# A change to a kernel

A Trainium2 kernel in raw Bass. Each change is traced through the code before it is run; then its result is given, and at the end why.

## The inputs

The reference program's inputs, by name, type and shape:

~~~text
x: float32 [4, 512, 128]
ctx_768: float32 [4, 32, 96]
L0_xattn_Wq: float32 [128, 128]
L0_xattn_bq: float32 [128]
L0_xattn_Wk: float32 [96, 128]
L0_xattn_bk: float32 [128]
L0_xattn_Wv: float32 [96, 128]
L0_xattn_bv: float32 [128]
L0_ffn_Wg: float32 [128, 8]
L0_ffn_alpha: float32 [8]
L0_ffn_ln_w: float32 [8, 128]
L0_ffn_ln_b: float32 [8, 128]
L0_ffn_fc1_w: float32 [8, 128, 512]
L0_ffn_fc1_b: float32 [8, 512]
L0_ffn_fc2_w: float32 [8, 512, 128]
L0_ffn_fc2_b: float32 [8, 128]
L1_xattn_Wq: float32 [128, 128]
L1_xattn_bq: float32 [128]
L1_xattn_Wk: float32 [96, 128]
L1_xattn_bk: float32 [128]
L1_xattn_Wv: float32 [96, 128]
L1_xattn_bv: float32 [128]
L1_xattn_Wo: float32 [128, 128]
L1_xattn_bo: float32 [128]
L1_ffn_rw1: float32 [128, 128]
L1_ffn_rb1: float32 [128]
L1_ffn_rw2: float32 [128, 8]
L1_ffn_rb2: float32 [8]
L1_ffn_we1: float32 [8, 128, 512]
L1_ffn_be1: float32 [8, 512]
L1_ffn_we2: float32 [8, 512, 128]
L1_ffn_be2: float32 [8, 128]
~~~

## The kernel

This version passes the check below. Parts that the changes do not touch are left out, as marked.

~~~python
from contextlib import ExitStack
import concourse.bass as bass
from concourse import mybir
F32 = mybir.dt.float32
BF16 = mybir.dt.bfloat16
I32 = mybir.dt.int32
U32 = mybir.dt.uint32
ALU = mybir.AluOpType
ACT = mybir.ActivationFunctionType
AX = mybir.AxisListType
P = 128
BATCHES, SEQ, D = 4, 512, 128
TB = SEQ // P
NT = BATCHES * TB
TOKENS = BATCHES * SEQ
KEYS, CTX = 32, 96
HEADS = 16
HD = D // HEADS
GROUP = P // KEYS
E, F = 8, 512
FC = F // P
TOP = 2
EPS = 1e-5
CLAMP = 10000.0
BIG = 3.4e38
REGION = TOKENS + P
PAD_ROW = E * REGION
FFN_TILES = (TOP * TOKENS + E * (P - 1)) // P
MAP = FFN_TILES + 1
W_ROW = D + 4
AT_DEST, AT_GATE = D, D + 1
NOWHERE = 1 << 20
UNROLL = 4
LOOPS = (FFN_TILES - 2) // UNROLL
assert FFN_TILES == 39 and LOOPS == 9
R_B1, R_LNW = {0: 0, 1: E * FC}, 2 * E * FC
R_LNB = R_LNW + E
R_RB1 = R_LNB + E
R_BV = R_RB1 + 1
R_BQ, R_BK = {1: R_BV + 1}, {1: R_BV + 2}
N_SMALL = R_BV + 3
R_BK[0], R_BQ[0] = N_SMALL, N_SMALL + 1
N_FIRST = 2
AT_B1, AT_B2, AT_NORM = F, F + FC, F + FC + D
W_TABLE = [AT_NORM + 2, AT_NORM]
STAGED = 4
def one(i):
    return bass.ds(i, 1)
def reached(j, n):
    return not isinstance(j, int) or j >= n
def build(nc, a, out, sent, contrib):
    with ExitStack() as ctx:
        def sb(name, shape, dt=F32):
            return ctx.enter_context(nc.sbuf_tensor(name, shape, dt))
        sems = {}
        def sem(name):
            if name not in sems:
                sems[name] = ctx.enter_context(nc.semaphore(name))
            return sems[name]
        bank = [ctx.enter_context(nc.psum_tensor(f"bank{i}", [P, 512], F32)) for i in range(8)]
        x_sb = sb("x_sb", [P, NT, D])
# ... lines 62 to 118 left out
        shift_r = sb("shift_r", [P, BATCHES, TB])
        z_r = sb("z_r", [P, 2, TB, D])
        zT_r = sb("zT_r", [P, SEQ])
        hidT = sb("hidT", [P, SEQ])
        logit = sb("logit", [P, TB, E])
# ... lines 124 to 140 left out
        alpha_of = sb("alpha_of", [P, TOP, TB])
        row = sb("row", [P, NT, TOP, W_ROW])
        count = sb("count", [P, E])
        pad_at = sb("pad_at", [P, E], I32)
# ... lines 145 to 180 left out
        SCALE = [float(D) ** -0.5, float(HD) ** -0.5]
        N_SMALL_DMAS = 10
        W3, W9, V5, = 2, 8, 8
        W1, W2, W4, W5, W6 = 2, 2, 5, 2, 8
        V1, V2, V3, V4, W7, W8 = 2, 3, 4, 8, 6, 6
        LOGITS = (6, 7)
        WEIGHED = (7, 1)
        block = ctx.enter_context(nc.Block())
        def steps(*stages):
            for step in range(BATCHES + max(lag for _, lag in stages)):
                for stage, lag in stages:
                    if 0 <= step - lag < BATCHES:
                        stage(step - lag)
        def nth(l, b):
            return l * BATCHES + b + 1
        def loads_before(l, u):
            return l * len(range(u, FFN_TILES, UNROLL))
        def vec(ap):
            return ap.rearrange("(o n) -> o n", o=1)
# ... lines 200 to 240 left out
                def load(i, c):
                    j = UNROLL * i + c
                    if reached(j, UNROLL):
                        sp.wait_ge(sem("x_turned"), before + j - UNROLL + 1)
                        sp.wait_ge(sem("meta_ready"), before + j - UNROLL + 1)
                    r = sp.value_load(row_base[0:1, one(j)], min_val=0, max_val=PAD_ROW)
                    sp.dma_start(xs[:, c % UNROLL, :], sent[l][bass.ds(r, P), :]).then_inc(sem(f"xs_loaded_{c % UNROLL}"), 16)
# ... lines 248 to 260 left out
                sp.wait_ge(sem("added"), nth(1, b))
# ... lines 262 to 264 left out
        def _(pool):
            g = nc.gpsimd
            def power_a(order, n0, n1):
                pool.wait_ge(sem("var_ready_a"), order)
                g.tensor_tensor(rstd[:, n0:n1], var_eps[:, n0:n1], minus_half[:, 0:n1 - n0], ALU.pow).then_inc(sem("rstd_ready_a"), 1)
            def power_r(l, b):
                k = TOP if l == 0 else 1
                pool.wait_ge(sem("var_ready_r"), nth(l, b))
                g.tensor_tensor(rstd_r[:, b, 0:k, :], var_r[:, b, 0:k, :], minus_half[:, 0:k * TB].rearrange("p (k t) -> p k t", k=k),
                                ALU.pow).then_inc(sem("rstd_ready_r"), 1)
# ... lines 275 to 286 left out
            g.memset(zero_i[:, :], 0)
            g.memset(row[:, :, :, D:], 0.0)
            g.memset(v_head[:, :, :, :], 0.0).then_inc(sem("v_cleared"), 1)
            g.memset(pad_tile[:, :], 0.0).then_inc(sem("const_step"), 1)
# ... lines 291 to 299 left out
            for k in range(TOP):
                g.iota(row[:, :, k, AT_DEST:AT_DEST + 1].bitcast(I32), pattern=[[P, NT], [0, 1]], base=k * TOKENS,
                       channel_multiplier=1)
            g.affine_select(out=head_mask[:, :], in_=head_mask[:, :], compare_op=ALU.is_ge, fill=0.0, base=0,
# ... lines 304 to 315 left out
            def scatter_ffn(l):
# ... lines 317 to 325 left out
                def send(i, c):
# ... lines 327 to 330 left out
                    pool.indirect_dma_start(
                        out=contrib[l], out_offset=bass.IndirectOffsetOnAxis(ap=meta[:, s, 0:1].bitcast(I32), axis=0),
                        in_=y_out[:, s, :], in_offset=None, bounds_check=last_place, oob_is_err=False)\
                        .then_inc(sem(f"y_sent_{s}"), 16)
                def body(i, c):
                    j = UNROLL * i + c
                    if not isinstance(j, int) or j + 1 < FFN_TILES:
                        copy_meta(i, c + 1)
                    send(i, c - 1)
# ... lines 340 to 348 left out
            def scatter_rows(l, b, t0, t1):
                pool.wait_ge(sem("slots_ready"), nth(l, b))
                pool.wait_ge(sem("rows_copied"), nth(l, b))
                pool.wait_ge(sem("rows_gated"), nth(l, b))
                for t in range(t0, t1):
                    for k in range(TOP):
                        pool.indirect_dma_start(
                            out=sent[l], out_offset=bass.IndirectOffsetOnAxis(ap=slot[:, b, k, t:t + 1], axis=0),
                            in_=row[:, TB * b + t, k, :], in_offset=None).then_inc(sem("rows_sent"), 16)
            def sum_back(l, b):
                pool.wait_ge(sem(f"back_{b}"), 16 * TOP * (l + 1))
                g.tensor_tensor(back[:, b, 0, :, :], back[:, b, 0, :, :], back[:, b, 1, :, :], ALU.add).then_inc(sem("back_summed"), 1)
            SPLIT = (TB - 1, TB // 2)
# ... lines 362 to 379 left out
        def _(pe):
            mm = nc.tensor.matmul
            def warm_up(n, dst):
                for _ in range(n):
                    mm(dst[:, :].rearrange("p (o q) -> p o q", o=4), nothing[:, :], nothing[:, :].unsqueeze(1).broadcast_to([P, 4, P]),
                       start=True, stop=True)
            def meanwhile(n, dst, lag):
                return (lambda b: warm_up(n, dst), lag)
            def keys(l, dst):
                mm(dst[:, 0:P], wk[l][:, :], ctxT[:, :], start=True, stop=True).then_inc(sem("k_ready"), 1)
            def values(l, dst):
                mm(dst[:, :].rearrange("p (b d) -> p b d", b=BATCHES), ones_f[0:1, :],
                   bias_row[0:1, l:l + 1, :].broadcast_to([1, BATCHES, D]), start=True, stop=False)
                for b in range(BATCHES):
                    m = mm(dst[:, D * b:D * (b + 1)], ctxT4[:, b, :, :].rearrange("c g k -> c (g k)"),
                           wv[l][:, :], start=False, stop=(b == BATCHES - 1))
                m.then_inc(sem("v_ready"), 1)
# ... lines 397 to 411 left out
            def turn(n, l, b, src, dst):
                pe.wait_ge(sem(f"z_ready_{n}"), nth(l, b))
                for t in range(TB):
                    m = nc.tensor.transpose(dst[:, P * t:P * (t + 1)], src[:, t, :], ident[:, :])
                m.then_inc(sem(f"z_turned_{n}"), 1)
            def turn_a0(b):
                turn("a", 0, b, z_a, bank[0])
            def project_q0(b):
                pe.wait_ge(sem("zT_copied_a"), nth(0, b))
                mm(bank[1][:, :], wq[0][:, :], zT_a[:, :], start=True, stop=True).then_inc(sem("q_done"), 1)
            def scores0(b):
                pe.wait_ge(sem("qT_copied"), nth(0, b))
                pe.wait_ge(sem("kT_ready"), 1)
                for t in range(TB):
                    m = mm(bank[2][:, KEYS * t:KEYS * (t + 1)], qT[:, b % 2, P * t:P * (t + 1)], kT[:, 0, KEYS * b:KEYS * (b + 1)],
                           start=True, stop=True)
                m.then_inc(sem("scores_done0"), 1)
            def turn_probs0(b):
                if b == 0:
                    pe.wait_ge(sem("v_wide_ready"), 1)
                pe.wait_ge(sem("probs_ready0"), b + 1)
                nc.tensor.transpose(bank[3][:, 0:P], shifted[:, :, :].rearrange("p t k -> p (t k)"), ident[:, :])\
                    .then_inc(sem("probs_turned0"), 1)
            def attend0(b):
                pe.wait_ge(sem("probsT_copied0"), b + 1)
                mm(bank[4][:, :], probsT[:, :], v_wide[:, b, :, :].rearrange("p t d -> p (t d)"), start=True, stop=True)\
                    .then_inc(sem("att_done"), 1)
            def turn_r(l, b):
                turn("r", l, b, z_r[:, b % 2, :, :], bank[5])
            def logits(l, b):
                pe.wait_ge(sem("zT_copied_r"), nth(l, b))
                if l == 0:
                    pe.wait_ge(sem("router_loaded0"), 16 * 2)
                feat, w = zT_r, wg
                if l == 1:
                    pe.wait_ge(sem("router_silu"), b + 1)
                    feat, w = hidT, rw2
                for t in range(TB):
                    m = mm(bank[LOGITS[l]][:, E * t:E * (t + 1)], feat[:, P * t:P * (t + 1)], w[:, :], start=True, stop=True)
                m.then_inc(sem("logits_done"), 1)
            def hidden1(b):
                pe.wait_ge(sem("zT_copied_r"), nth(1, b))
                mm(bank[0][:, :], rw1[:, :], zT_r[:, :], start=True, stop=True).then_inc(sem("router_hidden"), 1)
            def rank(l, b):
                pe.wait_ge(sem("picked_ready"), nth(l, b))
                pe.wait_ge(sem("consts_ready"), 1)
                rank = bank[6][:, 64:64 + TB * E]
                chosen = picked[:, :, :].rearrange("p t e -> p (t e)")
                mm(rank, earlier[:, :], chosen, start=True, stop=False)
                for s in range(1, TB):
                    mm(rank[:, E * s:], ones_b[:, :], chosen[:, 0:E * (TB - s)], start=False, stop=False)
                mm(rank.rearrange("p (t e) -> p t e", e=E), ones_b[:, :], picked_before[:, :].unsqueeze(1).broadcast_to([P, TB, E]),
                   start=False, stop=True).then_inc(sem("rank_done"), 1)
            def count_experts(l):
                pe.wait_ge(sem("picked_summed"), nth(l, BATCHES - 1))
                pe.wait_ge(sem("rank_read"), nth(l, BATCHES - 1))
                mm(bank[6][:, 0:E], ones_b[:, :], picked_before[:, :], start=True, stop=True).then_inc(sem("counts_done"), 1)
# ... lines 469 to 476 left out
            def finish_preparing():
                values(1, bank[0])
                for n in range(BATCHES):
                    m = mm(bank[1][0:1, D * n:D * (n + 1)], v_mean[:, n:n + 1], wo[:, :], start=True, stop=True)
                m.then_inc(sem("even_row_done"), 1)
            def ffn(l):
                before = l * FFN_TILES
                def turn_rows(i, c):
                    j, s = UNROLL * i + c, c % UNROLL
                    pe.wait_ge(sem(f"xs_loaded_{s}"), 16 * (loads_before(l, s) + i + c // UNROLL + 1))
                    if reached(j, 2):
                        pe.wait_ge(sem("xT_ready"), before + j - 1)
                    nc.tensor.transpose(bank[c % 2][:, 0:P], xs[:, s, 0:D], ident[:, :]).then_inc(sem("x_turned"), 1)
                def up(i, c):
                    j, h = UNROLL * i + c, c % 2
                    pe.wait_ge(sem("xT_ready"), before + j + 1)
                    pe.wait_ge(sem("staged"), before + j + 1)
                    if reached(j, 2):
                        pe.wait_ge(sem("hid_biased"), before + j - 1)
                    for f in range(FC):
                        m = mm(bank[2 + h][:, P * f:P * (f + 1)], staged[:, c % STAGED, P * f:P * (f + 1)], xT[:, h, :],
                               start=True, stop=True)
                    m.then_inc(sem("up_done"), 1)
                def down(i, c):
                    j, h = UNROLL * i + c, c % 2
                    e = pe.value_load(expert[0:1, one(j)], min_val=0, max_val=E - 1)
                    pe.wait_ge(sem("hid_ready"), before + j + 1)
                    if reached(j, 2):
                        pe.wait_ge(sem("y_biased"), before + j - 1)
                    for f in range(FC):
                        m = mm(bank[4 + h][:, 0:D], hid[:, h, P * f:P * (f + 1)],
                               w2[l][:, one(e), f, :].rearrange("p o d -> p (o d)"), start=(f == 0), stop=(f == FC - 1))
                    m.then_inc(sem("down_done"), 1)
                def body(i, c):
                    j = UNROLL * i + c
                    if not isinstance(j, int) or j + 1 < FFN_TILES:
                        turn_rows(i, c + 1)
                    if not isinstance(j, int) or j < FFN_TILES:
                        up(i, c)
                    if reached(j, 1):
                        down(i, c - 1)
                turn_rows(0, 0)
                for j in range(UNROLL + 1):
                    body(0, j)
                with pe.Fori(1, LOOPS) as i:
                    for c in range(1, UNROLL + 1):
                        body(i, c)
                for j in range(UNROLL * LOOPS + 1, FFN_TILES + 1):
                    body(LOOPS, j - UNROLL * LOOPS)
            def turn_a1(b):
                turn("a", 1, b, z_a, bank[0])
            def project_q1(b):
                pe.wait_ge(sem("zT_copied_a"), nth(1, b))
                mm(bank[0][:, :], wq[1][:, :], zT_a[:, :], start=True, stop=True).then_inc(sem("q_done"), 1)
# ... lines 531 to 538 left out
            def turn_probs1(n):
                pe.wait_ge(sem("exp_done1"), n + 1)
                for c in range(TB):
                    m = nc.tensor.transpose(bank[4 + n % 2][:, P * c:P * (c + 1)],
                                            sc[:, n % 2, GROUP * c:GROUP * (c + 1), :].rearrange("p h k -> p (h k)"), ident[:, :])
                m.then_inc(sem("p_turned1"), 1)
# ... lines 545 to 553 left out
            def turn_att1(b):
                pe.wait_ge(sem("att_ready1"), TB * (b + 1))
                if b >= 1:
                    pe.wait_ge(sem("attT_copied1"), b)
                for t in range(TB):
                    m = nc.tensor.transpose(bank[6][:, P * t:P * (t + 1)], att[:, b % 2, t, :], ident[:, :])
                m.then_inc(sem("att_turned1"), 1)
            def attention1():
                pe.wait_ge(sem("v_head_ready"), 2)
                turn_a1(0)
                warm_up(W3, bank[2])
                project_q1(0)
                warm_up(W3, bank[2])
                scores1(0)
                scores1(1)
                warm_up(W9, bank[7])
                for n in range(NT):
                    b, t = divmod(n, TB)
                    if n + 2 < NT:
                        scores1(n + 2)
                    else:
                        pe.wait_ge(sem("nan_seen"), n + 1)
                        warm_up(W8, bank[2 + n % 2])
                    if n >= 1:
                        weigh(n - 1)
                    if t == 0 and b + 1 < BATCHES:
                        turn_a1(b + 1)
                    if t == 1 and b + 1 < BATCHES:
                        project_q1(b + 1)
                    turn_probs1(n)
                    if t == 2 and b >= 1:
                        turn_att1(b - 1)
                pe.wait_ge(sem("nan_seen"), NT)
                mm(bank[0][:, 0:NT], ones_f[:, :], nan_seen[:, :], start=True, stop=True).then_inc(sem("nan_summed"), 1)
                weigh(NT - 1)
                warm_up(W7, bank[2])
                output1(0)
                turn_att1(BATCHES - 1)
            def output1(b):
                pe.wait_ge(sem("out_bias_ready"), 1)
                pe.wait_ge(sem("att_kept1"), b + 1)
                out = bank[4 - b % 2]
                mm(out[:, :].rearrange("p (t d) -> p t d", t=TB), ones_f[0:1, :], out_bias[0:1, b:b + 1, :].broadcast_to([1, TB, D]),
                   start=True, stop=False)
                for t in range(TB):
                    m = mm(out[:, D * t:D * (t + 1)], attT[:, b, t, :], wo[:, :], start=False, stop=(t == TB - 1))
                m.then_inc(sem("att_done"), 1)
            setup()
            idle = bank[7]
            steps((turn_probs0, 1), meanwhile(W2, idle, 1), (attend0, 1), (lambda b: turn_r(0, b), 2), (lambda b: logits(0, b), 2),
                  meanwhile(W1, idle, 2), (turn_a0, 0), (project_q0, 0), meanwhile(W4, idle, 2),
                  (lambda b: rank(0, b), 2), meanwhile(W5, idle, 0), (scores0, 0), (prepare, 1), meanwhile(W6, idle, 1))
            count_experts(0)
            finish_preparing()
            pe.wait_ge(sem("v_head_ready"), 2)
            pe.wait_ge(sem("even_row_ready"), 1)
            pe.wait_ge(sem("w2_loaded0"), 16 * 2)
            warm_up(14, bank[2])
            ffn(0)
            pe.wait_ge(sem("back_summed"), 1)
            warm_up(10, bank[2])
            attention1()
            pe.wait_ge(sem("router_loaded1"), 16 * 3)
            idle = bank[2]
            warm_up(V5, idle)
            steps((lambda b: turn_r(1, b), 1), meanwhile(V1, idle, 1), (hidden1, 1), meanwhile(V2, idle, 1), (lambda b: logits(1, b), 1),
                  (lambda b: output1(b + 1) if b + 1 < BATCHES else None, 0), meanwhile(V3, idle, 1), (lambda b: rank(1, b), 1), meanwhile(V4, idle, 1))
            count_experts(1)
            pe.wait_ge(sem("w2_loaded1"), 16 * 2)
            pe.wait_ge(sem("map_ready"), 2)
            warm_up(14, bank[2])
            ffn(1)
        @block.scalar
        def _(act):
            s = nc.scalar
            first = [(R_BK[0], 1, vec(a["L0_xattn_bk"])), (R_BQ[0], 1, vec(a["L0_xattn_bq"]))]
            for r, n, src in first:
                act.dma_start(first_rows[r - R_BK[0]:r - R_BK[0] + n, :], src).then_inc(sem("first_loaded"), 16)
            act.dma_start(bias_row[0:1, 0, :], vec(a["L0_xattn_bv"])).then_inc(sem("first_loaded"), 16)
            act.wait_ge(sem("ident_ready"), 1)
            s.activation(act_start[:, :], ident[:, 0:1], ACT.Exp)
            def normalise_a0(b):
                act.wait_ge(sem("shift_ready_a"), 1 if b == 0 else 2)
                for t in range(TB):
                    n = TB * b + t
                    m = s.activation(z_a[:, t, :], x_sb[:, n, :], ACT.Identity, scale=rstd[:, n:n + 1], bias=shift_a[:, n:n + 1])
                m.then_inc(sem("z_ready_a"), 1)
            def spread_v_wide(b):
                if b > 0:
                    return
                act.wait_ge(sem("v_cleared"), 1)
                act.wait_ge(sem("v_ready"), 1)
                for r in range(GROUP):
                    p = slice(KEYS * r, KEYS * (r + 1))
                    m = s.copy(v_wide[p, :, r, :], bank[3][p, :].rearrange("p (b d) -> p b d", b=BATCHES))
                m.then_inc(sem("v_wide_ready"), 1)
            def spread_v_head():
                act.wait_ge(sem("v_cleared"), 2)
                act.wait_ge(sem("v_ready"), 2)
                for r in range(GROUP):
                    p = slice(KEYS * r, KEYS * (r + 1))
                    m = s.copy(v_head[p, :, r::GROUP, 0:HD], bank[0][p, :].rearrange("p (b h d) -> p b h d", b=BATCHES, d=HD)[:, :, r::GROUP, :])
                m.then_inc(sem("v_head_ready"), 1)
            def copy_zT(n, l, b, dst, src):
                act.wait_ge(sem(f"z_turned_{n}"), nth(l, b))
                s.copy(dst[:, :], src[:, :]).then_inc(sem(f"zT_copied_{n}"), 1)
            def add_bq(l, b):
                act.wait_ge(sem("q_done"), nth(l, b))
                s.activation(qT[:, b % 2, :], bank[1 - l][:, :], ACT.Identity, bias=col[:, R_BQ[l]:R_BQ[l] + 1]).then_inc(sem("qT_copied"), 1)
            def exp0(b):
                act.wait_ge(sem("shifted0"), b + 1)
                s.activation(shifted[:, :, :], shifted[:, :, :], ACT.Exp).then_inc(sem("exp_done0"), 1)
            def copy_probsT0(b):
                act.wait_ge(sem("probs_turned0"), b + 1)
                s.copy(probsT[:, :], bank[3][:, 0:P]).then_inc(sem("probsT_copied0"), 1)
            def copy_rows(l, b):
                act.wait_ge(sem("z_ready_r"), nth(l, b))
                for t in range(TB):
                    n = TB * b + t
                    if l == 0:
                        m = s.activation(row[:, n, :, 0:D], x_sb[:, n:n + 1, :].broadcast_to([P, TOP, D]), ACT.Identity,
                                         bias=shift_r[:, b, t:t + 1], scale=rstd_r[:, b, 1, t:t + 1])
                    else:
                        m = s.copy(row[:, n, :, 0:D], z_r[:, b % 2, t:t + 1, :].broadcast_to([P, TOP, D]))
                m.then_inc(sem("rows_copied"), 1)
            def silu1(b):
                act.wait_ge(sem("router_hidden"), b + 1)
                s.activation(hidT[:, :], bank[0][:, :], ACT.Silu, bias=col[:, R_RB1:R_RB1 + 1]).then_inc(sem("router_silu"), 1)
            def ratio_of(l, b):
                act.wait_ge(sem("gap_ready"), nth(l, b))
                s.activation(ratio[:, :], gap[:, :], ACT.Exp).then_inc(sem("ratio_ready"), 1)
            def ffn(l):
                before = l * FFN_TILES
                func = [ACT.Gelu_apprx_tanh, ACT.Silu][l]
                def copy_xT(i, c):
                    j, h = UNROLL * i + c, c % 2
                    act.wait_ge(sem("x_turned"), before + j + 1)
                    if reached(j, 2):
                        act.wait_ge(sem("up_done"), before + j - 1)
                    if l == 0:
                        act.wait_ge(sem("staged"), before + j + 1)
                        m = s.activation(xT[:, h, :], bank[h][:, 0:P], ACT.Identity, scale=staged[:, c % STAGED, AT_NORM:AT_NORM + 1],
                                         bias=staged[:, c % STAGED, AT_NORM + 1:AT_NORM + 2])
                    else:
                        m = s.copy(xT[:, h, :], bank[h][:, 0:P])
                    m.then_inc(sem("xT_ready"), 1)
                def activate(i, c):
                    j, h = UNROLL * i + c, c % 2
                    act.wait_ge(sem("hid_biased"), before + j + 1)
                    s.activation(hid[:, h, :], hid[:, h, :], func).then_inc(sem("hid_ready"), 1)
                def apply_gate(i, c):
                    j, q = UNROLL * i + c, c % UNROLL
                    act.wait_ge(sem("y_biased"), before + j + 1)
                    act.wait_ge(sem("meta_ready"), before + j + 1)
                    if reached(j, UNROLL):
                        act.wait_ge(sem(f"y_sent_{q}"), 16 * (loads_before(l, q) + i + c // UNROLL))
                    s.activation(y_out[:, q, :], y_raw[:, c % 2, :], ACT.Copy, scale=meta[:, q, 1:2]).then_inc(sem("y_gated"), 1)
                def body(i, c):
                    j = UNROLL * i + c
                    if not isinstance(j, int) or j + 1 < FFN_TILES:
                        copy_xT(i, c + 1)
                    if not isinstance(j, int) or j < FFN_TILES:
                        activate(i, c)
                    if reached(j, 1):
                        apply_gate(i, c - 1)
                copy_xT(0, 0)
                for j in range(UNROLL + 1):
                    body(0, j)
                with act.Fori(1, LOOPS) as i:
                    for c in range(1, UNROLL + 1):
                        body(i, c)
                for j in range(UNROLL * LOOPS + 1, FFN_TILES + 1):
                    body(LOOPS, j - UNROLL * LOOPS)
            def load_back(l):
                for u in range(UNROLL):
                    act.wait_ge(sem(f"y_sent_{u}"), 16 * loads_before(l + 1, u))
                for b in range(BATCHES):
                    src = contrib[l][TOKENS + b * SEQ:TOKENS + (b + 1) * SEQ, :]
                    act.dma_start(back[:, b, 1, :, :], src.rearrange("(t p) d -> p t d", p=P)).then_inc(sem(f"back_{b}"), 16)
            def find_nan(n):
                act.wait_ge(sem("clipped1"), n + 1)
                if n >= 2:
                    act.wait_ge(sem("nan_seen"), n - 1)
                s.activation(nan_junk[:, n % 2, :], bank[2 + n % 2][:, :], ACT.Tanh, accum_out=nan_seen[:, n:n + 1])\
                    .then_inc(sem("nan_seen"), 1)
            def copy_pT(n):
                act.wait_ge(sem("p_turned1"), n + 1)
                s.copy(pT[:, n % 2, :], bank[4 + n % 2][:, :]).then_inc(sem("pT_copied1"), 1)
            def copy_attT(b):
                act.wait_ge(sem("att_turned1"), b + 1)
                s.copy(attT[:, b, :, :].rearrange("p t q -> p (t q)"), bank[6][:, :]).then_inc(sem("attT_copied1"), 1)
            def attention1():
                copy_zT("a", 1, 0, zT_a, bank[0])
                add_bq(1, 0)
                for n in range(NT):
                    b, t = divmod(n, TB)
                    find_nan(n)
                    if n >= 1:
                        copy_pT(n - 1)
                    act.wait_ge(sem("shift_done1"), n + 1)
                    s.activation(sc[:, n % 2, :, :], sc[:, n % 2, :, :], ACT.Exp).then_inc(sem("exp_done1"), 1)
                    if t == 0 and b + 1 < BATCHES:
                        copy_zT("a", 1, b + 1, zT_a, bank[0])
                    if t == 1 and b + 1 < BATCHES:
                        add_bq(1, b + 1)
                    if t == 3 and b >= 1:
                        copy_attT(b - 1)
                copy_pT(NT - 1)
                copy_attT(BATCHES - 1)
            act.wait_ge(sem("cols_ready"), 1)
            normalise_a0(0)
            steps((copy_probsT0, 1), (lambda b: copy_zT("r", 0, b, zT_r, bank[5]), 2), (lambda b: copy_zT("a", 0, b, zT_a, bank[0]), 0),
                  (lambda b: copy_rows(0, b), 2), (lambda b: add_bq(0, b), 0), (spread_v_wide, 0),
                  (lambda b: ratio_of(0, b), 2), (exp0, 0), (lambda b: normalise_a0(b + 1) if b + 1 < BATCHES else None, 0))
            spread_v_head()
            ffn(0)
            load_back(0)
            attention1()
            steps((lambda b: copy_zT("r", 1, b, zT_r, bank[5]), 1), (silu1, 1), (lambda b: copy_rows(1, b), 1),
                  (lambda b: ratio_of(1, b), 1))
            ffn(1)
            load_back(1)
        @block.vector
        def _(dve):
            v = nc.vector
            dve_steps = [0]
            def then_wait(m):
                dve_steps[0] += 1
                m.then_inc(sem("dve_step"), 1)
                dve.wait_ge(sem("dve_step"), dve_steps[0])
            def per_tile(ap, n):
                return ap.unsqueeze(2).broadcast_to([P, TB, n])
            def stats_a(l, n0, n1):
                for n in range(n0, n1):
                    m = v.bn_stats(bn[:, n, :], x_sb[:, n, :])
                then_wait(m)
                for n in range(n0, n1):
                    m = v.bn_aggr(mv[:, n, :], bn[:, n, :])
                then_wait(m)
                v.tensor_scalar(var_eps[:, n0:n1], mv[:, n0:n1, 1], EPS, None, ALU.add).then_inc(sem("var_ready_a"), 1)
            def normalise_a(l, b, powers):
                dve.wait_ge(sem("rstd_ready_a"), powers)
                for t in range(TB):
                    n = TB * b + t
                    m = v.tensor_scalar(z_a[:, t, :], x_sb[:, n, :], mv[:, n, 0:1], rstd[:, n:n + 1], ALU.subtract, ALU.mult)
                m.then_inc(sem("z_ready_a"), 1)
            def setup():
                v.memset(nothing[:, :], 0.0).then_inc(sem("nothing_ready"), 1)
                dve.wait_ge(sem("ctx_turned"), 1)
                v.tensor_copy(ctxT[:, :], bank[1][0:CTX, 0:P]).then_inc(sem("ctxT_ready"), 1)
                v.tensor_copy(ctxT4[:, :, :, :], bank[1][0:CTX, 0:P].rearrange("c (b k) -> c b k", b=BATCHES)
                              .unsqueeze(2).broadcast_to([CTX, BATCHES, GROUP, KEYS])).then_inc(sem("ctxT_ready"), 1)
                dve.wait_ge(sem("x_first"), 16)
                stats_a(0, 0, TB)
                dve.wait_ge(sem("ctxT_ready"), 2)
                then_wait(v.tensor_reduce(ctx_mean[:, :], ctxT[:, :].rearrange("c (b k) -> c b k", b=BATCHES), AX.X, ALU.add))
                v.tensor_scalar(ctx_mean[:, :], ctx_mean[:, :], 1.0 / KEYS, None, ALU.mult).then_inc(sem("ctx_mean_ready"), 1)
                dve.wait_ge(sem("cols_turned"), 1)
                v.tensor_copy(col[:, N_SMALL:], bank[0][:, 0:N_FIRST]).then_inc(sem("cols_ready"), 1)
                shift_a0(0, TB, 1)
                dve.wait_ge(sem("k_ready"), 1)
                dve.wait_ge(sem("cols_ready"), 1)
                v.tensor_scalar(kT[:, 0, :], bank[2][:, 0:P], col[:, R_BK[0]:R_BK[0] + 1], SCALE[0], ALU.add, ALU.mult)\
                    .then_inc(sem("kT_ready"), 1)
            def prepare(b):
                if b == 0:
# ... lines 820 to 822 left out
                    v.tensor_scalar(kT[:, 1, :], bank[5][:, 0:P], col[:, R_BK[1]:R_BK[1] + 1], SCALE[1], ALU.add, ALU.mult)\
                        .then_inc(sem("kT_ready"), 1)
                    v.tensor_scalar(v_mean[:, :], bank[5][:, P:P + BATCHES], col[:, R_BV:R_BV + 1], None, ALU.add)\
                        .then_inc(sem("v_mean_ready"), 1)
                    dve.wait_ge(sem("v_cleared"), 2)
# ... lines 828 to 834 left out
            def finish_preparing():
                dve.wait_ge(sem("even_row_done"), 1)
                v.tensor_copy(even_row[:, :, :], bank[1][0:1, :].rearrange("o (b d) -> o b d", b=BATCHES)).then_inc(sem("even_row_ready"), 1)
            def stats_rest(b):
                if b == 0:
                    dve.wait_ge(sem("x_rest"), 16)
                    stats_a(0, TB, NT)
            def shift_a0(n0, n1, powers):
                dve.wait_ge(sem("rstd_ready_a"), powers)
                v.scalar_tensor_tensor(out=shift_a[:, n0:n1], in0=mv[:, n0:n1, 0], scalar=-1.0, in1=rstd[:, n0:n1],
                                       op0=ALU.mult, op1=ALU.mult).then_inc(sem("shift_ready_a"), 1)
            def shift_scores0(b):
                dve.wait_ge(sem("scores_done0"), b + 1)
                scores = bank[2][:, 0:TB * KEYS].rearrange("p (t k) -> p t k", k=KEYS)
                then_wait(v.tensor_reduce(top_score[:, :], scores, AX.X, ALU.max))
                v.tensor_tensor(shifted[:, :, :], scores, per_tile(top_score[:, :], KEYS), ALU.subtract).then_inc(sem("shifted0"), 1)
            def normalise_probs0(b):
                dve.wait_ge(sem("exp_done0"), b + 1)
                then_wait(v.tensor_reduce(prob_sum[:, :], shifted[:, :, :], AX.X, ALU.add))
                then_wait(v.reciprocal(prob_scale[:, :], prob_sum[:, :]))
                v.tensor_tensor(shifted[:, :, :], shifted[:, :, :], per_tile(prob_scale[:, :], KEYS), ALU.mult).then_inc(sem("probs_ready0"), 1)
            def add_attention(l, b):
                mine = x_sb[:, TB * b:TB * (b + 1), :]
                dve.wait_ge(sem("att_done"), nth(l, b))
                src = bank[4] if l == 0 else bank[4 - b % 2]
                then_wait(v.tensor_tensor(mine, mine, src[:, :].rearrange("p (t d) -> p t d", t=TB), ALU.add))
                for t in range(TB):
                    m = v.bn_stats(bn_r[:, t, :], x_sb[:, TB * b + t, :])
                then_wait(m)
                for t in range(TB):
                    m = v.bn_aggr(mv_r[:, t, :], bn_r[:, t, :])
                then_wait(m)
                m = v.tensor_scalar(var_r[:, b, 0, :], mv_r[:, :, 1], EPS, None, ALU.add)
                if l == 0:
                    m = v.tensor_scalar(var_r[:, b, 1, :], mv_r[:, :, 1], 1.0 + EPS, EPS * EPS, ALU.mult, ALU.add)
                m.then_inc(sem("var_ready_r"), 1)
            def normalise_r(l, b):
                dve.wait_ge(sem("rstd_ready_r"), nth(l, b))
                if l == 0:
                    v.scalar_tensor_tensor(out=shift_r[:, b, :], in0=mv_r[:, :, 0], scalar=-1.0, in1=rstd_r[:, b, 1, :],
                                           op0=ALU.mult, op1=ALU.mult)
                elif b >= 2:
                    dve.wait_ge(sem("rows_copied"), nth(1, b - 2))
                for t in range(TB):
                    m = v.tensor_scalar(z_r[:, b % 2, t, :], x_sb[:, TB * b + t, :], mv_r[:, t, 0:1], rstd_r[:, b, 0, t:t + 1],
                                        ALU.subtract, ALU.mult)
                m.then_inc(sem("z_ready_r"), 1)
            def add_normalised1(b):
                mine = x_sb[:, TB * b:TB * (b + 1), :]
                dve.wait_ge(sem("z_ready_r"), nth(1, b))
                v.tensor_tensor(mine, mine, z_r[:, b % 2, :, :], ALU.add).then_inc(sem("z_added1"), 1)
            def pick(l, b):
                bc_e = [P, TB, E]
                dve.wait_ge(sem("logits_done"), nth(l, b))
                lg = bank[LOGITS[l]][:, 0:TB * E].rearrange("p (t e) -> p t e", e=E)
                if l == 0:
                    then_wait(v.tensor_copy(logit[:, :, :], lg))
                else:
                    then_wait(v.tensor_tensor(logit[:, :, :], lg, rb2[:, :].unsqueeze(1).broadcast_to(bc_e), ALU.add))
                by_e = desc[:, :].unsqueeze(1).broadcast_to(bc_e)
                src = logit
                for k in range(TOP):
                    then_wait(v.tensor_reduce(best[:, k, :], src[:, :, :], AX.X, ALU.max))
                    then_wait(v.tensor_tensor(tied[:, :, :], src[:, :, :], per_tile(best[:, k, :], E), ALU.is_equal))
                    then_wait(v.tensor_tensor(tied[:, :, :], tied[:, :, :], by_e, ALU.mult))
                    then_wait(v.tensor_reduce(key[:, k, :], tied[:, :, :], AX.X, ALU.max))
                    then_wait(v.tensor_tensor(hot[:, k, :, :], by_e, per_tile(key[:, k, :], E), ALU.is_equal))
                    if k == 0:
                        then_wait(v.scalar_tensor_tensor(out=rest[:, :, :], in0=hot[:, 0, :, :], scalar=-BIG, in1=logit[:, :, :],
                                                         op0=ALU.mult, op1=ALU.add))
                        src = rest
                v.tensor_tensor(picked[:, :, :], hot[:, 0, :, :], hot[:, 1, :, :], ALU.add).then_inc(sem("picked_ready"), 1)
                v.tensor_tensor(gap[:, :], best[:, 1, :], best[:, 0, :], ALU.subtract).then_inc(sem("gap_ready"), 1)
            def place(l, b):
                alphas = alpha[:, :].unsqueeze(1).broadcast_to([P, TOP * TB, E])
                if l == 0:
                    v.tensor_tensor(alpha_hot[:, :, :, :].rearrange("p k t e -> p (k t) e"), hot[:, :, :, :].rearrange("p k t e -> p (k t) e"),
                                    alphas, ALU.mult).then_inc(sem("alpha_step"), 1)
                dve.wait_ge(sem("picked_ready"), nth(l, b))
                then_wait(v.tensor_reduce(picked_now[:, :], picked[:, :, :].rearrange("p t e -> p e t"), AX.X, ALU.add))
                dve.wait_ge(sem("rank_done"), nth(l, b))
                v.tensor_tensor(row_of[:, :, :], bank[6][:, 64:64 + TB * E].rearrange("p (t e) -> p t e", e=E),
                                region_at[:, :].unsqueeze(1).broadcast_to([P, TB, E]), ALU.add).then_inc(sem("rank_read"), 1)
                v.tensor_tensor(picked_before[:, :], picked_before[:, :], picked_now[:, :], ALU.add).then_inc(sem("picked_summed"), 1)
                dve.wait_ge(sem("rank_read"), nth(l, b))
                m = v.tensor_tensor(spread[:, :, :, :], hot[:, :, :, :], row_of[:, :, :].unsqueeze(1).broadcast_to([P, TOP, TB, E]), ALU.mult)
                dve.wait_ge(sem("ratio_ready"), nth(l, b))
                then_wait(v.tensor_scalar(total[:, :], ratio[:, :], 1.0, None, ALU.add))
                v.reciprocal(gate[:, 0, :], total[:, :]).then_inc(sem("gates"), 1)
                then_wait(v.tensor_reduce(slot_f[:, :, :], spread[:, :, :, :], AX.X, ALU.add))
                v.tensor_copy(slot[:, b, :, :], slot_f[:, :, :]).then_inc(sem("slots_ready"), 1)
                dve.wait_ge(sem("gates"), 2 * nth(l, b) - 2 + 1)
                v.tensor_tensor(gate[:, 1, :], gate[:, 0, :], ratio[:, :], ALU.mult).then_inc(sem("gates"), 1)
                out = row[:, TB * b:TB * (b + 1), :, AT_GATE]
                if l == 0:
                    dve.wait_ge(sem("alpha_step"), 2 * b + 1)
                    v.tensor_reduce(alpha_of[:, :, :], alpha_hot[:, :, :, :], AX.X, ALU.add).then_inc(sem("alpha_step"), 1)
                    dve.wait_ge(sem("alpha_step"), 2 * b + 2)
                dve.wait_ge(sem("gates"), 2 * nth(l, b) - 2 + 2)
                if l == 0:
                    v.tensor_tensor(out, gate[:, :, :].rearrange("p k t -> p t k"), alpha_of[:, :, :].rearrange("p k t -> p t k"), ALU.mult)\
                        .then_inc(sem("rows_gated"), 1)
                else:
                    v.tensor_copy(out, gate[:, :, :].rearrange("p k t -> p t k")).then_inc(sem("rows_gated"), 1)
            def map_tiles(l):
                by_tile = [P, MAP, E]
                dve.wait_ge(sem("counts_done"), l + 1)
                then_wait(v.tensor_copy(count[:, :], bank[6][:, 0:E]))
                v.tensor_tensor(pad_at[:, :], count[:, :], region_at[:, :], ALU.add).then_inc(sem("pad_known"), 1)
                then_wait(v.tensor_scalar(count_up[:, :], count[:, :], float(P - 1), None, ALU.add))
                then_wait(v.tensor_scalar(tiles_i[:, :], count_up[:, :], 7, None, ALU.arith_shift_right))
                then_wait(v.tensor_copy(tiles_f[:, :], tiles_i[:, :]))
                then_wait(v.tensor_tensor_scan(tiles_end[:, :], ones_f[:, 0:E], tiles_f[:, :], 0.0, ALU.mult, ALU.add))
                then_wait(v.tensor_tensor(passed[:, :, :], tiles_end[:, :].unsqueeze(1).broadcast_to(by_tile),
                                          tile_no[:, :].unsqueeze(2).broadcast_to(by_tile), ALU.is_le))
                then_wait(v.tensor_reduce(expert_f[:, :], passed[:, :, :], AX.X, ALU.add))
                then_wait(v.tensor_tensor(passed[:, :, :], passed[:, :, :], tiles_f[:, :].unsqueeze(1).broadcast_to(by_tile), ALU.mult))
                then_wait(v.tensor_reduce(first_f[:, :], passed[:, :, :], AX.X, ALU.add))
                then_wait(v.tensor_tensor(first_f[:, :], tile_no[:, :], first_f[:, :], ALU.subtract))
                then_wait(v.scalar_tensor_tensor(out=first_f[:, :], in0=expert_f[:, :], scalar=float(REGION // P), in1=first_f[:, :],
                                                 op0=ALU.mult, op1=ALU.add))
                v.tensor_scalar(row_base[:, :], first_f[:, :], float(P), float(PAD_ROW), ALU.mult, ALU.min)
                v.tensor_scalar(expert[:, :], expert_f[:, :], float(E - 1), None, ALU.min).then_inc(sem("map_ready"), 1)
                dve.wait_ge(sem("map_ready"), l + 1)
            def ffn(l):
                before = l * FFN_TILES
                def stage(i, c):
                    j = UNROLL * i + c
                    e = dve.value_load(expert[0:1, one(UNROLL * i + c)], min_val=0, max_val=E - 1)
                    if reached(j, STAGED):
                        dve.wait_ge(sem("y_biased"), before + j - STAGED + 1)
                    v.tensor_copy(staged[:, c % STAGED, 0:W_TABLE[l]], table[l][:, one(e), :].rearrange("p o f -> p (o f)")).then_inc(sem("staged"), 1)
                def add_b1(i, c):
                    j, h = UNROLL * i + c, c % 2
                    dve.wait_ge(sem("up_done"), before + j + 1)
                    dve.wait_ge(sem("staged"), before + j + 1)
                    if reached(j, 2):
                        dve.wait_ge(sem("down_done"), before + j - 1)
                    v.tensor_tensor(hid[:, h, :].rearrange("p (f q) -> p f q", f=FC), bank[2 + h][:, :].rearrange("p (f q) -> p f q", f=FC),
                                    staged[:, c % STAGED, AT_B1:AT_B2].unsqueeze(2).broadcast_to([P, FC, P]), ALU.add)\
                        .then_inc(sem("hid_biased"), 1)
                def add_b2(i, c):
                    j, h = UNROLL * i + c, c % 2
                    dve.wait_ge(sem("down_done"), before + j + 1)
                    if reached(j, 2):
                        dve.wait_ge(sem("y_gated"), before + j - 1)
                    v.tensor_tensor(y_raw[:, h, :], bank[4 + h][:, 0:D], staged[:, c % STAGED, AT_B2:AT_NORM], ALU.add)\
                        .then_inc(sem("y_biased"), 1)
                def body(i, c):
                    j = UNROLL * i + c
                    if not isinstance(j, int) or j < FFN_TILES:
                        add_b1(i, c)
                    if not isinstance(j, int) or j + 2 < FFN_TILES:
                        stage(i, c + 2)
                    if reached(j, 1):
                        add_b2(i, c - 1)
                stage(0, 0)
                stage(0, 1)
                for j in range(UNROLL + 1):
                    body(0, j)
                with dve.Fori(1, LOOPS) as i:
                    for c in range(1, UNROLL + 1):
                        body(i, c)
                for j in range(UNROLL * LOOPS + 1, FFN_TILES + 1):
                    body(LOOPS, j - UNROLL * LOOPS)
            def add_back(l, b):
                mine = x_sb[:, TB * b:TB * (b + 1), :]
                dve.wait_ge(sem("back_summed"), nth(l, b))
                v.tensor_tensor(mine, mine, back[:, b, 0, :, :], ALU.add).then_inc(sem("added"), 1)
            def residual1(b):
                add_back(0, b)
                dve.wait_ge(sem("added"), nth(0, b))
                stats_a(1, TB * b, TB * (b + 1))
            def attention1():
                for n in range(NT + 3):
                    h = n % 2
                    b, t = divmod(n, TB)
                    if n >= 3:
                        divide(n - 3)
                    if n < NT:
                        scores = bank[2 + h][:, :].rearrange("p (h k) -> p h k", k=KEYS)
                        dve.wait_ge(sem("scores_done1"), n + 1)
                        if n == 0:
                            normalise_a(1, 1, 2 + 2)
                        if t == TB - 1 and b + 2 < BATCHES:
                            normalise_a(1, b + 2, 2 + b + 3)
                        then_wait(v.tensor_reduce(max_all[:, n, :], scores, AX.X, ALU.max))
                        then_wait(v.tensor_scalar(max_clip[:, n, :], max_all[:, n, :], -CLAMP, CLAMP, ALU.max, ALU.min))
                        if n >= 2:
                            dve.wait_ge(sem("p_turned1"), n - 1)
                        v.scalar_tensor_tensor(out=sc[:, h, :, :], in0=scores, scalar=-CLAMP,
                                               in1=max_clip[:, n, :].unsqueeze(2).broadcast_to([P, HEADS, KEYS]), op0=ALU.max, op1=ALU.subtract)\
                            .then_inc(sem("clipped1"), 1)
                        dve.wait_ge(sem("clipped1"), n + 1)
                        v.tensor_scalar(sc[:, h, :, :], sc[:, h, :, :], 0.0, None, ALU.min).then_inc(sem("shift_done1"), 1)
                        if n < BATCHES - 2:
                            residual1(n + 2)
                    if n == NT:
                        guard_against_nan()
                        keep_att1(0)
            def divide(n):
                dve.wait_ge(sem("weighed1"), n + 1)
                got = bank[WEIGHED[n % 2]][:, 0:HEADS * (HD + 1)].rearrange("p (h d) -> p h d", d=HD + 1)
                then_wait(v.reciprocal(head_scale[:, n % 2, :], got[:, :, HD]))
                v.tensor_tensor(att[:, n // TB % 2, n % TB, :].rearrange("p (h d) -> p h d", d=HD), got[:, :, 0:HD],
                                head_scale[:, n % 2, :].unsqueeze(2).broadcast_to([P, HEADS, HD]), ALU.mult).then_inc(sem("att_ready1"), 1)
            def guard_against_nan():
                dve.wait_ge(sem("nan_summed"), 1)
                then_wait(v.tensor_reduce(nan_sum[:, :], bank[0][:, 0:NT], AX.X, ALU.add))
                then_wait(v.tensor_tensor(all_numbers[:, :], nan_sum[:, :], nan_sum[:, :], ALU.is_equal))
                v.tensor_scalar(keep_bits[:, :], all_numbers[:, :], -1.0, None, ALU.mult)
                then_wait(v.tensor_scalar(guard[:, :], all_numbers[:, :], -1.0, 1.0, ALU.mult, ALU.add))
                dve.wait_ge(sem("even_row_ready"), 1)
                v.scalar_tensor_tensor(out=out_bias[:, :, :], in0=even_row[:, :, :], scalar=guard[0:1, 0:1],
                                       in1=bias_row[0:1, 2:3, :].broadcast_to([1, BATCHES, D]), op0=ALU.mult, op1=ALU.add)\
                    .then_inc(sem("out_bias_ready"), 1)
            def keep_att1(b):
                dve.wait_ge(sem("attT_copied1"), b + 1)
                mine = attT[:, b, :, :].rearrange("p t q -> p (t q)").bitcast(I32)
                v.tensor_tensor(mine, mine, keep_bits[:, :].broadcast_to([P, SEQ]), ALU.bitwise_and).then_inc(sem("att_kept1"), 1)
            setup()
            v.memset(picked_before[:, :], 0.0)
            dve.wait_ge(sem("router_loaded0"), 16 * 2)
            steps((normalise_probs0, 1), (lambda b: normalise_r(0, b), 2), (stats_rest, 0), (lambda b: shift_a0(TB, NT, 2) if b == 0 else None, 0),
                  (lambda b: add_attention(0, b), 1), (lambda b: pick(0, b), 2), (lambda b: place(0, b), 2), (shift_scores0, 0),
                  (prepare, 1))
            map_tiles(0)
            finish_preparing()
            dve.wait_ge(sem("table_filled"), 1)
            dve.wait_ge(sem("w1_loaded0"), 16)
            dve.wait_ge(sem("w2_loaded0"), 16 * 2)
            ffn(0)
            residual1(0)
            residual1(1)
            normalise_a(1, 0, 2 + 1)
            v.memset(picked_before[:, :], 0.0)
            attention1()
            dve.wait_ge(sem("router_loaded1"), 16 * 3)
            steps((lambda b: normalise_r(1, b), 1), (lambda b: keep_att1(b + 1) if b + 1 < BATCHES else None, 0),
                  (lambda b: add_attention(1, b), 0), (add_normalised1, 1), (lambda b: pick(1, b), 1), (lambda b: place(1, b), 1))
            map_tiles(1)
            dve.wait_ge(sem("w1_loaded1"), 16)
            dve.wait_ge(sem("w2_loaded1"), 16 * 2)
            ffn(1)
            for b in range(BATCHES):
                add_back(1, b)
_INS = ['x', 'ctx_768', 'L0_xattn_Wq', 'L0_xattn_bq', 'L0_xattn_Wk', 'L0_xattn_bk', 'L0_xattn_Wv', 'L0_xattn_bv',
        'L0_ffn_Wg', 'L0_ffn_alpha', 'L0_ffn_ln_w', 'L0_ffn_ln_b', 'L0_ffn_fc1_w', 'L0_ffn_fc1_b', 'L0_ffn_fc2_w',
        'L0_ffn_fc2_b', 'L1_xattn_Wq', 'L1_xattn_bq', 'L1_xattn_Wk', 'L1_xattn_bk', 'L1_xattn_Wv', 'L1_xattn_bv',
        'L1_xattn_Wo', 'L1_xattn_bo', 'L1_ffn_rw1', 'L1_ffn_rb1', 'L1_ffn_rw2', 'L1_ffn_rb2', 'L1_ffn_we1',
        'L1_ffn_be1', 'L1_ffn_we2', 'L1_ffn_be2']
def kernel(**inputs):
    import numpy as _np
    import concourse.bacc as _bacc
    from concourse import mybir as _mybir
    from concourse.bass_utils import run_bass_kernel_spmd as _run
    nc = _bacc.Bacc("TRN2", target_bir_lowering=False, num_devices=1)
    arrays, aps = {}, {}
    for name in _INS:
        arr = _np.ascontiguousarray(inputs[name])
        arrays[f"in_{name}"] = arr
        aps[name] = nc.dram_tensor(f"in_{name}", arr.shape, _mybir.dt.from_np(arr.dtype), kind="ExternalInput").ap()
    out = nc.dram_tensor("out_0", (BATCHES, SEQ, D), F32, kind="ExternalOutput").ap()
    sent = [nc.dram_tensor(f"sent{l}", (PAD_ROW + P, W_ROW), F32, kind="Internal").ap() for l in range(2)]
    contrib = [nc.dram_tensor(f"contrib{l}", (TOP * TOKENS, D), F32, kind="Internal").ap() for l in range(2)]
    build(nc, aps, out, sent, contrib)
    r = _run(nc, [arrays], core_ids=[0])
    return r.results[0]["out_0"]
~~~

## The check

Each version is built for the chip and then run in the instruction-level simulator with its race detector on. The run must end, and the outputs must be finite and agree with the reference within bounds. A version can fail by a data race, a semaphore race, a deadlock, NaN or inf, wrong values, a read of memory that it has not written, or a refusal by the build. The simulator fills memory that was never written with NaN and refuses most reads of bytes that still belong to an earlier tile.

## Change 1, to the kernel above

~~~diff
--- before.py
+++ after.py
@@ -616,8 +616,8 @@
             pe.wait_ge(sem("router_loaded1"), 16 * 3)
             idle = bank[2]
             warm_up(V5, idle)
-            steps((lambda b: turn_r(1, b), 1), meanwhile(V1, idle, 1), (hidden1, 1), meanwhile(V2, idle, 1), (lambda b: logits(1, b), 1),
-                  (lambda b: output1(b + 1) if b + 1 < BATCHES else None, 0), meanwhile(V3, idle, 1), (lambda b: rank(1, b), 1), meanwhile(V4, idle, 1))
+            steps((lambda b: output1(b + 1) if b + 1 < BATCHES else None, 0), (hidden1, 1), meanwhile(V1, idle, 1), (lambda b: turn_r(1, b), 0), meanwhile(V2, idle, 1), (lambda b: logits(1, b), 1),
+                  meanwhile(V3, idle, 1), (lambda b: rank(1, b), 1), meanwhile(V4, idle, 1))
             count_experts(1)
             pe.wait_ge(sem("w2_loaded1"), 16 * 2)
             pe.wait_ge(sem("map_ready"), 2)
@@ -769,7 +769,7 @@
             ffn(0)
             load_back(0)
             attention1()
-            steps((lambda b: copy_zT("r", 1, b, zT_r, bank[5]), 1), (silu1, 1), (lambda b: copy_rows(1, b), 1),
+            steps((silu1, 1), (lambda b: copy_zT("r", 1, b, zT_r, bank[5]), 0), (lambda b: copy_rows(1, b), 1),
                   (lambda b: ratio_of(1, b), 1))
             ffn(1)
             load_back(1)
@@ -881,8 +881,8 @@
                 m.then_inc(sem("z_ready_r"), 1)
             def add_normalised1(b):
                 mine = x_sb[:, TB * b:TB * (b + 1), :]
-                dve.wait_ge(sem("z_ready_r"), nth(1, b))
-                v.tensor_tensor(mine, mine, z_r[:, b % 2, :, :], ALU.add).then_inc(sem("z_added1"), 1)
+                dve.wait_ge(sem("rows_copied"), nth(1, b))
+                v.tensor_tensor(mine, mine, row[:, TB * b:TB * (b + 1), 0, 0:D], ALU.add).then_inc(sem("z_added1"), 1)
             def pick(l, b):
                 bc_e = [P, TB, E]
                 dve.wait_ge(sem("logits_done"), nth(l, b))
@@ -1070,12 +1070,17 @@
             v.memset(picked_before[:, :], 0.0)
             attention1()
             dve.wait_ge(sem("router_loaded1"), 16 * 3)
-            steps((lambda b: normalise_r(1, b), 1), (lambda b: keep_att1(b + 1) if b + 1 < BATCHES else None, 0),
-                  (lambda b: add_attention(1, b), 0), (add_normalised1, 1), (lambda b: pick(1, b), 1), (lambda b: place(1, b), 1))
+            keep_att1(1)
+            add_attention(1, 0)
+            steps((lambda b: normalise_r(1, b), 0), (lambda b: pick(1, b), 1), (lambda b: place(1, b), 1),
+                  (lambda b: add_attention(1, b + 1) if b + 1 < BATCHES else None, 0),
+                  (lambda b: keep_att1(b + 2) if b + 2 < BATCHES else None, 0))
             map_tiles(1)
             dve.wait_ge(sem("w1_loaded1"), 16)
             dve.wait_ge(sem("w2_loaded1"), 16 * 2)
             ffn(1)
+            for b in range(BATCHES):
+                add_normalised1(b)
             for b in range(BATCHES):
                 add_back(1, b)
 _INS = ['x', 'ctx_768', 'L0_xattn_Wq', 'L0_xattn_bq', 'L0_xattn_Wk', 'L0_xattn_bk', 'L0_xattn_Wv', 'L0_xattn_bv',
~~~

### Trace

1. The diff by hunk.
 - PE layer-1 `steps`: `output1(b+1)` moves first, `hidden1` keeps lag 1, and `turn_r` goes from lag 1 to lag 0 after `hidden1`. It touches banks 0, 3, 4, 5, 6, 7.
 - ACT `steps`: `silu1` (lag 1) goes before `copy_zT("r")`, now lag 0. It touches `zT_r`, `hidT`, bank 5.
 - `add_normalised1`: waits on `rows_copied` instead of `z_ready_r`, and reads `row[..., 0, 0:D]` instead of `z_r`; it still writes `x_sb` and increments `z_added1`.
 - DVE: `keep_att1(1)` and `add_attention(1, 0)` are hoisted; `normalise_r` is at lag 0, `pick`/`place` at lag 1, `add_attention(b+1)` and `keep_att1(b+2)` at the end of each step. `add_normalised1` leaves `steps` and runs four times after `ffn(1)`, just before the `add_back(1, b)` loop.

2. Queue orders by hand.
 - PE: output1(1), turn_r(0) | output1(2), hidden1(0), turn_r(1), logits(0), rank(0) | output1(3), hidden1(1), turn_r(2), logits(1), rank(1) | hidden1(2), turn_r(3), logits(2), rank(2) | hidden1(3), logits(3), rank(3).
 - ACT: zT(0) | silu(0), zT(1), rows(0), ratio(0) | ... | silu(3), rows(3), ratio(3).
 - DVE: keep(1), add(0) | norm(0), add(1), keep(2) | norm(1), pick(0), place(0), add(2), keep(3) | norm(2), pick(1), place(1), add(3) | norm(3), pick(2), place(2) | pick(3), place(3).

3. Is there a cycle? `output1(1)` needs `att_kept1` 2, given by the hoisted keep(1). `output1(2)` needs 3, from keep(2), which stands before pick(0). `output1(3)` needs 4, from keep(3) after place(0), whose rank(0) PE issued a step earlier. norm(2) needs `rows_copied` of nth(1,0)=5; ACT reaches rows(0) after zT(1), which needs turn_r(1), which needs norm(1). All are earlier. In the last trip pick(3) needs logits(3), after hidden1(3) and silu(3). The printed queues hold no cycle. norm(1) now precedes place(0) and needs Pool's `power_r(1,1)`; Pool's layer-1 order is in left-out lines, so nothing is concluded from it.

4. `zT_r` has one buffer. Could copy_zT(1) overwrite it while hidden1(0) reads? ACT runs `silu1(0)` first, which holds on `act.wait_ge(sem("router_hidden"), b + 1)`, the completion of hidden1(0). Closed. Bank 5: turn_r(1) follows hidden1(0), which waited `zT_copied_r` for batch 0, so the read of bank 5 is over.

5. `hidT` and bank 0: silu(1) waits for hidden1(1), which PE issues after logits(0); the Trainium skill states that matmuls complete in program order, so logits(0) has read `hidT`. Bank 0 is rewritten by hidden1(1) after logits(0) waited `router_silu` 1. Both close.

6. Banks 4 and 3: output1(2) rewrites bank 4, which add(0) read. `att_kept1` 3 comes from keep(2), issued after add(0)'s `then_wait`. output1(3) rewrites bank 3 behind keep(3), which follows add(1). Bank 7: logits(1) follows rank(0), which waited `picked_ready`, and pick(0) has read the logits by then. Bank 6: rank(1) waits for pick(1), after place(0) read the rank. No conflict arises.

7. `z_r[b%2]`: norm(2) overwrites slot 0. Its wait on rows(0) covers the ACT read. Does it cover turn_r(0)? ACT's rows(0) stands behind zT(0), which waited `z_turned_r`. The third reader, `add_normalised1`, no longer reads `z_r`. `mv_r` is read by norm(b) before add(b+1) rewrites it, with add's `then_wait` steps between.

8. The new operand `row[:, TB*b:TB*(b+1), 0, 0:D]` has shape [P, 4, 128] in SBUF, matching `mine`. `copy_rows(1, b)` writes both k copies with `z_r`, so the value is the same one. The wait nth(1,b) is 5 to 8 and orders ACT's write before the read. Row scatters only read it. Legal for VectorE, and the bytes are written.

9. Now `x_sb` at the tail. The DVE stream after `ffn(1)` is add_normalised1(0), (1), (2), (3), add_back(1,0), (1), (2), (3). `add_normalised1(b)` writes `x_sb[:, 4b:4b+4, :]` and ends with `.then_inc(sem("z_added1"), 1)`. `add_back(1, b)` runs `dve.wait_ge(sem("back_summed"), nth(l, b))` and then reads and rewrites the same `mine`. What orders the two? No printed DVE line waits on `z_added1`.

10. Could `back_summed` carry the order? Its increment is in Pool's `sum_back`, which waits on `back_{b}`; ACT's share of that DMA waits on `y_sent_u`, itself behind `y_gated` and `y_biased`. The last `y_biased` is add_b2 of tile 38, issued before add_normalised1(0). So this printed chain can be satisfied without any of the four additions having finished. SP's share of the load is in left-out lines and is not guessed at.

11. Does program order on DVE suffice? The Trainium skill, on the Vector engine, warns that the DRAIN does not make a same-engine read-after-write safe and that the compiler wants a semaphore for it. It also notes that one intervening op removed the stale read in measurement, and here three ops stand between. That is timing, however, not an order a race detector can see. The code elsewhere agrees: `residual1` follows `add_back` with `dve.wait_ge(sem("added"), ...)`, and `add_attention` uses `then_wait` after writing `x_sb`.

12. What did the old placement have? `add_normalised1(b)` was followed by `pick`, whose `then_wait` calls waited on later DVE instructions, and by `place`, `map_tiles` and `ffn(1)`. Those waits covered the write long before `add_back`. After the move no `then_wait` or own-semaphore wait lies between writer and reader, for any b from 0 to 3.

13. Weighing. The reordered pipeline closes on banks 0, 3, 4, 5, 6, 7 and on `zT_r`, `hidT`, `z_r`, `row`. The unordered pair is `add_normalised1(b)`'s write of `x_sb` against `add_back(1, b)`'s read and write of it, present on every schedule at the tail. Pool's unseen order stays a smaller doubt. The forecast is a data race on `x_sb`.

Verdict before the run: it fails with a data race (chance of passing: 17 in 100).

### Result

The version failed with a data race.

~~~text
RaceCondition: Single-core race (core 0)
READ(x_sb) without proper synchronization with prior op WRITE(x_sb) which is DVE instruction #820, but this READ is only synchronized with DVE instructions through #819.
Prior Instruction I-5464 : DVE TensorTensor wait:S[rows_copied]>=5 out=[dt.float32@x_sb_set:[[2048, 128], [1, 512]]] in=[dt.float32@x_sb_set:[[2048, 128], [1, 512]], dt.float32@row_set:[[4224, 128], [264, 4], [1, 128]]] op=AluOpType.add  update:S[z_added1]++1
Current Instruction I-5472 : DVE TensorTensor wait:S[back_summed]>=5 out=[dt.float32@x_sb_set:[[2048, 128], [1, 512]]] in=[dt.float32@x_sb_set:[[2048, 128], [1, 512]], dt.float32@back_set:[[4096, 128], [1, 512]]] op=AluOpType.add  update:S[added]++1
~~~

## Trying a fix

Step 9 found it: I-5464, DVE instruction #820, is `add_normalised1(0)`, and I-5472 is `add_back(1, 0)`, synchronised only through #819. The moved loop set it off. A DVE wait for all four `z_added1` increments before the `add_back` loop covers every batch.

~~~diff
--- before.py
+++ after.py
@@ -1082,4 +1082,5 @@
             for b in range(BATCHES):
                 add_normalised1(b)
+            dve.wait_ge(sem("z_added1"), BATCHES)
             for b in range(BATCHES):
                 add_back(1, b)
~~~

The four additions raise `z_added1` to 4 = `BATCHES`, and all stand before the wait, so it can be met and leaves none of their increments uncounted. Each later read and write of `x_sb` by `add_back(1, b)` is then ordered. The simulated run had already reached the tail, so an earlier deadlock is unlikely. What remains is a left-out user of `z_added1` or a fault in the last transfers or values, a small risk. Chance of passing: 93 in 100.

The patched version passed the check.

The pass confirms that waiting on the additions' own semaphore closes the race in the simulator; the patched version was not run on a chip. It cures the fault and keeps the change, but adds more order than needed: `add_back(1, 0)` needs the first addition alone, yet waits for all four. A wait for `b + 1` on `z_added1` inside the `add_back` loop would be the narrower form.

## Why change 1 failed

The deciding rule comes from the message, and agrees with the Trainium skill on VectorE: program order alone does not make a same-engine read-after-write safe. Before the change, the `then_wait` calls in `pick` covered each addition. Chip harm is unclear: that page measured stale reads between consecutive operations, and one intervening operation removed them; here three intervene, and this case was not run on a chip.

The trace in hindsight. Steps 9 to 12 decided it, and they hold: no DVE wait on `z_added1`, no order through `back_summed`, and the lost `then_wait` calls. Step 1's lists are short: the warm-ups in the PE hunk also write bank 2, and `silu1` also reads bank 0. Step 10 rested partly on left-out code: the first lines of `send`, where a wait on `y_gated` would likely stand, and SP's share of the load are not printed, though the message confirms that `back_summed` at 5 does not cover the addition. The pass of the patched version settles step 3's doubt about Pool's unseen order for the simulator only; the other reordered buffers and banks also passed there, in one run together.

To carry over. When a write is moved closer to a later access of the same bytes on VectorE, list the waits that the old code between them supplied, and check that some wait or an explicit drain still covers the write, a wait through its own increment or through that of a later VectorE compute instruction, as the `then_wait` calls in `pick` did.
